# A change to a kernel

A Trainium2 kernel in Tile for eight cores. Each change is traced through the code before it is run; then its result is given, and at the end why.

## The inputs

From the reference program:

~~~python
kernel_name = 'mk_adaln_ffn_d1_seqx_r8_eb8bde'
~~~

The reference program's inputs, by name, type and shape, before any split over the cores:

~~~text
x: bfloat16 [128, 32, 256]
cond_2048: bfloat16 [128, 256]
L0_cond_W_ih: bfloat16 [256, 768]
L0_cond_W_hh: bfloat16 [256, 768]
L0_cond_b_ih: bfloat16 [768]
L0_cond_b_hh: bfloat16 [768]
L0_ffn_w_gate_up: bfloat16 [2048, 256]
L0_ffn_w_proj: bfloat16 [256, 1024]
~~~

## The kernel

This version passes the check below. Lines that stand in the diff are not repeated here, as marked.

~~~python
import concourse.bass as bass
import concourse.tile as tile
from concourse import mybir
F32 = mybir.dt.float32
BF = mybir.dt.bfloat16
ACTF = mybir.ActivationFunctionType
# ... lines 7 to 12 stand in the diff
        "x": (CORES, None, None),
        "cond_2048": (CORES, None),
        "L0_ffn_w_gate_up": (CORES, None),
        "L0_ffn_w_proj": (None, CORES),
    }
def kernel(tc, ins, outs):
    nc = tc.nc
    x, cond = ins["x"], ins["cond_2048"]
    w_ih, w_hh = ins["L0_cond_W_ih"], ins["L0_cond_W_hh"]
    b_ih, b_hh = ins["L0_cond_b_ih"], ins["L0_cond_b_hh"]
    w_gu, w_pj = ins["L0_ffn_w_gate_up"], ins["L0_ffn_w_proj"]
    out = outs[0]
# ... lines 25 to 68 stand in the diff
        )
        nc.sync.dma_start(
            out=wn[:, 8:12, :].rearrange("p (a g) e -> p a (g e)", a=2),
            in_=w_pj[:, :].rearrange("(a p) h -> p a h", p=128),
        )
        for c in range(1, 4):
            nc.sync.dma_start(out=xt[c][:], in_=xsrc(8 * c, 8))
        for i, (t0, n) in enumerate(groups):
            if n == 8:
                xtail[i] = xt[t0 // 8]
            else:
                xtail[i] = cp.tile([n * B, 256], BF, name=f"xtail{i}")
                nc.sync.dma_start(out=xtail[i][:], in_=xsrc(t0, n))
        nc.gpsimd.memset(ident[:], 0.0)
        nc.gpsimd.affine_select(
            out=ident[:], in_=ident[:], compare_op=ALU.not_equal, fill=1.0,
            base=0, pattern=[[-1, 128]], channel_multiplier=1,
# ... lines 86 to 95 stand in the diff
            base=-6, pattern=[[-1, 6]], channel_multiplier=1,
        )
        nc.gpsimd.affine_select(
# ... lines 99 to 119 stand in the diff
                replica_groups=group,
                shared_outs=[every[:]] + [r[:] for r in recv],
                sems=1 + len(groups),
# ... lines 123 to 200 stand in the diff
            live = [0]
# ... lines 202 to 327 stand in the diff
            def quant_transpose():
                p = pp.tile([128, 768], BF, name="g")
                w = wq[:].rearrange("p g e -> p (g e)")
                for k in range(2):
                    for a in range(2):
                        nc.tensor.transpose(p[:, k * 256 + a * 128 : k * 256 + a * 128 + 128],
# ... lines 334 to 426 stand in the diff
~~~

## The check

Each version is built for the chip and then run in the instruction-level simulator with its race detector on. The run must end, and the outputs must be finite and agree with the reference within bounds. A version can fail by a data race, a semaphore race, a deadlock, NaN or inf, wrong values, a read of memory that it has not written, or a refusal by the build. The simulator fills memory that was never written with NaN and refuses most reads of bytes that still belong to an earlier tile. Tile gives a tile its slot at its first write; tiles of one tag take their slots in the order in which the code first writes them, while other ready work may be reordered; a deadlock over slots is found when the kernel is built.

## Change 1, to the kernel above

~~~diff
--- before.py
+++ after.py
@@ -7,6 +7,7 @@
 ALU = mybir.AluOpType
 ET = mybir.EngineType
 B, T, D, H = 16, 32, 256, 1024
+EPS = 1.1920928955078125e-07
 CORES = ("core_a", "core_b", "hbm")
 def input_shard_spec():
     return {
@@ -25,44 +26,57 @@
     group = [list(range(8))]
     with (
         tc.sbuf_pool(name="const", bufs=1) as cp,
-        tc.sbuf_pool(name="work", bufs=3) as wp,
-        tc.psum_pool(name="psum", bufs=2) as pp,
+        tc.sbuf_pool(name="work", bufs=4) as wp,
+        tc.psum_pool(name="ring", bufs=1) as rp,
+        tc.psum_pool(name="psum", bufs=6) as pp,
     ):
         ident = cp.tile([128, 128], BF, name="ident")
         xt = [cp.tile([128, 256], BF, name=f"xt{c}") for c in range(4)]
-        xtail = {}
-        wih = cp.tile([128, 2, 768], BF, name="wih")
-        whh = cp.tile([128, 2, 768], BF, name="whh")
+        wih_rn = cp.tile([128, 2, 2, 256], BF, name="wih_rn")
+        wih_z = cp.tile([128, 2, 256], BF, name="wih_z")
+        whh_rn = cp.tile([128, 2, 2, 256], BF, name="whh_rn")
+        whh_z = cp.tile([128, 2, 256], BF, name="whh_z")
+        whv = cp.tile([128, 2, 2, 256], BF, name="whv")
         ct = cp.tile([B, 256], BF, name="ct")
         bias = cp.tile([12, 128], BF, name="bias")
         wn = cp.tile([128, 12, 64], BF, name="wn")
-        x2 = [cp.tile([128, 2, 128], BF, name=f"x2_{c}") for c in range(4)]
-        x4 = [cp.tile([128, 2, 128], BF, name=f"x4_{c}") for c in range(4)]
+        x2 = cp.tile([128, 2, T * B], BF, name="x2")
+        x4 = cp.tile([128, 2, T * B], BF, name="x4")
         hT = cp.tile([128, 2, T * B], BF, name="hT")
         h0 = cp.tile([128, 2, B], BF, name="h0")
         H0 = cp.tile([128, 2, B], BF, name="H0")
         wsend = cp.tile([128, 768], BF, name="wsend")
         every = cp.tile([128, 8, 768], BF, name="every")
-        tr = [cp.tile([128, 2, B, 2], F32, name=f"tr{i}") for i in range(2)]
         selz = cp.tile([12, 6], BF, name="selz")
         sel4 = cp.tile([12, 6], BF, name="sel4")
-        selR = cp.tile([12, 2, B], BF, name="selR")
-        selZ = cp.tile([12, 2, B], BF, name="selZ")
+        selRZ = cp.tile([12, 2, 2, B], BF, name="selRZ")
         selN = cp.tile([12, 2, B, 2], BF, name="selN")
+        tRZ = cp.tile([128, 2, 2, B], F32, name="tRZ")
+        tN = cp.tile([128, 2, B, 2], F32, name="tN")
+        tr = [cp.tile([128, 2, B, 2], F32, name=f"tr{i}") for i in range(2)]
         ones = cp.tile([128, 1], BF, name="ones")
         mhalf = cp.tile([128, 1], F32, name="mhalf")
         warm = cp.tile([128, 8], F32, name="warm")
         pieces = [(4 * i, 4, 4) for i in range(7)] + [(28, 2, 8), (30, 1, 8), (31, 1, 4)]
         groups = [(0, 8), (8, 8), (16, 8), (24, 6), (30, 2)]
         recv = [cp.tile([128, n, 256], BF, name=f"recv{i}") for i, (_, n) in enumerate(groups)]
+        xtail = {}
+        RZ = rp.tile([128, 8, 2, 2, B], F32, name="RZ")
+        Nb = rp.tile([128, 8, 2, B, 2], F32, name="Nb")
         def xsrc(t0, n):
             return x[:, t0 : t0 + n, :].rearrange("b t d -> t b d")
-        nc.sync.dma_start(out=xt[0][:], in_=xsrc(0, 8))
-        nc.scalar.dma_start(out=bias[0:6, :], in_=b_ih[:].rearrange("(m p) -> m p", p=128))
-        nc.scalar.dma_start(out=bias[6:12, :], in_=b_hh[:].rearrange("(m p) -> m p", p=128))
-        nc.sync.dma_start(out=wih[:], in_=w_ih[:, :].rearrange("(k p) n -> p k n", p=128))
-        nc.scalar.dma_start(out=ct[:], in_=cond[:, :])
-        nc.sync.dma_start(out=whh[:], in_=w_hh[:, :].rearrange("(k p) n -> p k n", p=128))
+        def wsrc(w, g):
+            return w[:, g * 256 : g * 256 + 256].rearrange("(k p) n -> p k n", p=128)
+        nc.gpsimd.dma_start(out=bias[0:6, :], in_=b_ih[:].rearrange("(m p) -> m p", p=128))
+        nc.gpsimd.dma_start(out=bias[6:12, :], in_=b_hh[:].rearrange("(m p) -> m p", p=128))
+        nc.gpsimd.dma_start(out=ct[:], in_=cond[:, :])
+        nc.sync.dma_start(out=wih_rn[:, :, 0, :], in_=wsrc(w_ih, 0))
+        nc.scalar.dma_start(out=xt[0][:], in_=xsrc(0, 8))
+        nc.sync.dma_start(out=wih_rn[:, :, 1, :], in_=wsrc(w_ih, 2))
+        nc.scalar.dma_start(out=whh_rn[:, :, 0, :], in_=wsrc(w_hh, 0))
+        nc.sync.dma_start(out=whh_rn[:, :, 1, :], in_=wsrc(w_hh, 2))
+        nc.scalar.dma_start(out=wih_z[:], in_=wsrc(w_ih, 1))
+        nc.sync.dma_start(out=whh_z[:], in_=wsrc(w_hh, 1))
         nc.sync.dma_start(
             out=wn[:, 0:8, :].rearrange("p (a g) e -> p a (g e)", a=2),
             in_=w_gu[:, :].rearrange("(a p) d -> p a d", p=128),
@@ -86,10 +100,10 @@
         )
         nc.vector.memset(warm[:], 0.0)
         nc.scalar.activation(out=warm[:], in_=warm[:], func=ACTF.Silu)
+        nc.vector.memset(ones[:], 1.0 / H)
+        nc.vector.memset(mhalf[:], -0.5)
         for i in range(2):
             nc.vector.memset(tr[i][:], 0.0)
-        nc.vector.memset(ones[:], 1.0)
-        nc.vector.memset(mhalf[:], -0.5)
         nc.gpsimd.memset(selz[:], 0.0)
         nc.gpsimd.affine_select(
             out=selz[:], in_=selz[:], compare_op=ALU.not_equal, fill=2.0,
@@ -99,21 +113,18 @@
             out=sel4[:], in_=selz[:], compare_op=ALU.not_equal, fill=4.0,
             base=0, pattern=[[-1, 6]], channel_multiplier=1,
         )
-        nc.gpsimd.tensor_copy(
+        nc.vector.tensor_copy(
             out=selN[:, :, :, 0], in_=selz[:, 4:6].unsqueeze(2).to_broadcast([12, 2, B])
         )
-        nc.gpsimd.tensor_copy(
+        nc.vector.tensor_copy(
             out=selN[:, :, :, 1], in_=sel4[:, 4:6].unsqueeze(2).to_broadcast([12, 2, B])
         )
         nc.gpsimd.affine_select(
-            out=selz[:], in_=selz[:], compare_op=ALU.not_equal, fill=2.0,
+            out=sel4[:], in_=selz[:], compare_op=ALU.not_equal, fill=2.0,
             base=0, pattern=[[-1, 6]], channel_multiplier=1,
         )
-        nc.gpsimd.tensor_copy(
-            out=selR[:], in_=selz[:, 0:2].unsqueeze(2).to_broadcast([12, 2, B])
-        )
-        nc.gpsimd.tensor_copy(
-            out=selZ[:], in_=selz[:, 2:4].unsqueeze(2).to_broadcast([12, 2, B])
+        nc.vector.tensor_copy(
+            out=selRZ[:].rearrange("p g m b -> p (g m) b"), in_=sel4[:, 0:4].unsqueeze(2).to_broadcast([12, 4, B])
         )
         with (
             tc.collective(
@@ -123,78 +134,50 @@
             ) as cc,
             tc.manual_schedule(engines={ET.PE, ET.Activation, ET.DVE, ET.Pool}),
         ):
-            mm = nc.tensor.matmul
+            def mm(o, lhsT, rhs, start=False):
+                nc.tensor.matmul(o, lhsT=lhsT, rhs=rhs, start=start, stop=False, skip_group_check=True)
+            pe_q, gi_q, act_q, dve_q, pool_q = [], [], [], [], []
             def x_transpose(c):
                 p = pp.tile([128, 2, 128], BF, name="g")
                 for k in range(2):
                     nc.tensor.transpose(p[:, k, :], xt[c][:, k * 128 : (k + 1) * 128], ident[:])
                 return p
-            def x_copy(c, p):
-                if c:
-                    nc.scalar.mul(out=x2[c][:], in_=p[:], mul=2.0)
-                else:
-                    nc.vector.tensor_scalar_mul(x2[c][:], p[:], 2.0)
-                nc.vector.tensor_scalar_mul(x4[c][:], p[:], 4.0)
-            Rt, Zt, Nt = {}, {}, {}
-            def gi_items(c):
+            def gi(g, t0, n):
+                ts = slice(t0 * B, (t0 + n) * B)
                 items = []
-                def openR():
-                    Rt[c // 2] = pp.tile([128, 16, 2, B], F32, name="r")
-                    mm(Rt[c // 2][:], lhsT=bias[:], rhs=selR[:].unsqueeze(1).to_broadcast([12, 16, 2, B]),
-                       start=True, stop=False, skip_group_check=True)
-                def openZ():
-                    Zt[c // 2] = pp.tile([128, 16, 2, B], F32, name="z")
-                    mm(Zt[c // 2][:], lhsT=bias[:], rhs=selZ[:].unsqueeze(1).to_broadcast([12, 16, 2, B]),
-                       start=True, stop=False, skip_group_check=True)
-                def openN():
-                    Nt[c] = pp.tile([128, 8, 2, B, 2], F32, name="n")
-                    mm(Nt[c][:].rearrange("p t m b s -> p t (m b s)"), lhsT=bias[:],
-                       rhs=selN[:].rearrange("p m b s -> p (m b s)").unsqueeze(1).to_broadcast([12, 8, 64]),
-                       start=True, stop=False, skip_group_check=True)
-                ts = slice(8 * (c % 2), 8 * (c % 2) + 8)
-                def one(g, m, k):
-                    lhsT = wih[:, k, g * 256 + m * 128 : g * 256 + m * 128 + 128]
-                    if g == 2:
-                        mm(Nt[c][:, :, m, :, 1], lhsT=lhsT, rhs=x4[c][:, k, :].rearrange("p (t b) -> p t b", b=B),
-                           start=False, stop=False, skip_group_check=True)
-                    else:
-                        dst = (Rt if g == 0 else Zt)[c // 2]
-                        mm(dst[:, ts, m, :], lhsT=lhsT, rhs=x2[c][:, k, :].rearrange("p (t b) -> p t b", b=B),
-                           start=False, stop=False, skip_group_check=True)
-                if c % 2 == 0:
-                    items.append((512, openR))
                 for m in range(2):
                     for k in range(2):
-                        items.append((128, lambda m=m, k=k: one(0, m, k)))
-                items.append((512, openN))
+                        def one(m=m, k=k):
+                            src = (x4 if g == 2 else x2)[:, k, ts].rearrange("p (t b) -> p t b", b=B)
+                            if g == 0:
+                                mm(RZ[:, t0 % 8 : t0 % 8 + n, 0, m, :], wih_rn[:, k, 0, m * 128 : m * 128 + 128], src)
+                            elif g == 2:
+                                mm(Nb[:, t0 % 8 : t0 % 8 + n, m, :, 1], wih_rn[:, k, 1, m * 128 : m * 128 + 128], src)
+                            else:
+                                mm(RZ[:, t0 % 8 : t0 % 8 + n, 1, m, :], wih_z[:, k, m * 128 : m * 128 + 128], src)
+                        items.append((max(32, n * B), one))
+                return items
+            def refill(g, t0):
+                if g == 2:
+                    o = Nb[:, t0 % 8 : t0 % 8 + 4].rearrange("p t m b s -> p t (m b s)")
+                    i = tN[:].rearrange("p m b s -> p (m b s)")
+                else:
+                    o = RZ[:, t0 % 8 : t0 % 8 + 4].rearrange("p t g m b -> p t (g m b)")
+                    i = tRZ[:].rearrange("p g m b -> p (g m b)")
+                nc.scalar.copy(o, i.unsqueeze(1).to_broadcast([128, 4, 64]))
+            def hr(t, w, v):
                 for m in range(2):
                     for k in range(2):
-                        items.append((128, lambda m=m, k=k: one(2, m, k)))
-                if c % 2 == 0:
-                    items.append((512, openZ))
+                        mm(RZ[:, t % 8, 0, m, :], w[:, k, 0, m * 128 : m * 128 + 128], v[:, k, :])
+            def hn(t, w, v):
                 for m in range(2):
                     for k in range(2):
-                        items.append((128, lambda m=m, k=k: one(1, m, k)))
-                return items
-            def wblk(g, m, k):
-                return whh[:, k, g * 256 + m * 128 : g * 256 + m * 128 + 128]
-            def hr(t, v):
-                for m in range(2):
-                    for k in range(2):
-                        mm(Rt[t // 16][:, t % 16, m, :], lhsT=wblk(0, m, k), rhs=v[:, k, :],
-                           start=False, stop=False, skip_group_check=True)
+                        mm(Nb[:, t % 8, m, :, :], w[:, k, 1, m * 128 : m * 128 + 128],
+                           v[:, k, :].unsqueeze(2).to_broadcast([128, B, 2]))
             def hz(t, v):
                 for m in range(2):
                     for k in range(2):
-                        mm(Zt[t // 16][:, t % 16, m, :], lhsT=wblk(1, m, k), rhs=v[:, k, :],
-                           start=False, stop=False, skip_group_check=True)
-            def hn(t, v):
-                for m in range(2):
-                    for k in range(2):
-                        mm(Nt[t // 8][:, t % 8, m, :, :], lhsT=wblk(2, m, k),
-                           rhs=v[:, k, :].unsqueeze(2).to_broadcast([128, B, 2]),
-                           start=False, stop=False, skip_group_check=True)
-            pe_q, gi_q, act_q, dve_q, pool_q = [], [], [], [], []
+                        mm(RZ[:, t % 8, 1, m, :], whh_z[:, k, m * 128 : m * 128 + 128], v[:, k, :])
             hm = [cp.tile([128, 8, n * B], BF, name=f"hm{i}") for i, (_, n) in enumerate(groups)]
             sq = [cp.tile([128, 8, n * B], BF, name=f"sq{i}") for i, (_, n) in enumerate(groups)]
             todo = [8 * n for _, n in groups]
@@ -202,126 +185,120 @@
             def unit(i, j0):
                 t0, n, nj = pieces[i]
                 nt = n * B
-                last = t0 == T - 1
                 gr = [q for q, (g0, gn) in enumerate(groups) if g0 <= t0 < g0 + gn][0]
                 off = (t0 - groups[gr][0]) * B
-                g = pp.tile([128, 2, nj, nt], F32, name="g")
-                first = True
-                for a in range(nj):
+                st = {}
+                def pe(a):
+                    if a == 0:
+                        st["g"] = pp.tile([128, 2, nj, nt], F32, name="g")
                     j = j0 + a
                     for s in range(2):
                         for k in range(2):
                             o = k * 256 + (j % 2) * 128
-                            rhs = Hlast[0][:, k, :] if last else hT[:, k, t0 * B : t0 * B + nt]
-                            mm(g[:, s, a, :], lhsT=every[:, 4 * s + j // 2, o : o + 128], rhs=rhs,
-                               start=first, stop=False, skip_group_check=True)
-                            first = False
+                            mm(st["g"][:, s, a, :], every[:, 4 * s + j // 2, o : o + 128], hT[:, k, t0 * B : t0 * B + nt],
+                               start=a == 0 and s == 0 and k == 0)
+                    if a == nj - 1:
+                        act_q.append((60 + nj * nt * 0.84, b))
                 def b():
                     sl = wp.tile([128, nj, nt], BF, name="sl")
-                    nc.scalar.activation(out=sl[:], in_=g[:, 0], func=ACTF.Silu, scale=0.5 if last else 1.0)
+                    nc.scalar.activation(out=sl[:], in_=st["g"][:, 0], func=ACTF.Silu, scale=0.5)
+                    hj = hm[gr][:, j0 : j0 + nj, off : off + nt]
                     def c():
-                        hj = hm[gr][:, j0 : j0 + nj, off : off + nt]
-                        if last:
-                            nc.vector.scalar_tensor_tensor(out=hj, in0=g[:, 1], scalar=0.5, in1=sl[:], op0=ALU.mult, op1=ALU.mult)
-                        else:
-                            nc.vector.tensor_mul(hj, sl[:], g[:, 1])
+                        nc.vector.tensor_mul(hj, sl[:], st["g"][:, 1])
                         live[0] -= 1
-                        def d():
-                            nc.gpsimd.tensor_mul(sq[gr][:, j0 : j0 + nj, off : off + nt], hj, hj)
-                            todo[gr] -= nj * n
-                            if gr == len(groups) - 1:
-                                if last:
-                                    pe_q.extend([(280, lambda j=j: proj(gr, j, 1), j == 0) for j in range(j0, j0 + nj)])
-                            elif todo[gr] == 0:
-                                pe_q[0:0] = [(280, lambda j=j: proj(gr, j, 1), j == 0) for j in range(8)]
-                        pool_q.append(d)
-                    dve_q.append((70 + nj * nt, c))
-                act_q.append(b)
+                    def d():
+                        nc.vector.tensor_mul(sq[gr][:, j0 : j0 + nj, off : off + nt], hj, hj)
+                        todo[gr] -= nj * n
+                        if todo[gr] == 0:
+                            pe_q[0:0] = [(288, lambda j=j: proj(gr, j), j == 0) for j in range(8)]
+                    dve_q.append((70 + nj * nt * 1.04, c))
+                    dve_q.append((70 + nj * nt * 0.52, d))
+                return [(4 * max(32, nt), lambda a=a: pe(a), a == 0) for a in range(nj)]
             po = {}
-            def proj(i, j0, nj):
+            def proj(i, j):
                 t0, n = groups[i]
                 nt = n * B
-                if j0 == 0:
+                if j == 0:
                     po[i] = pp.tile([128, 257], F32, name="g")
+                    for jj in range(8):
+                        mm(po[i][:nt, 256:257], sq[i][:, jj, :], ones[:], start=jj == 0)
                 p = po[i]
-                for j in range(j0, j0 + nj):
-                    mm(p[:nt, 0:256], lhsT=hm[i][:, j, :], rhs=every[:, j, 512:768],
-                       start=j == 0, stop=False, skip_group_check=True)
-                    mm(p[:nt, 256:257], lhsT=sq[i][:, j, :], rhs=ones[:], start=False, stop=False, skip_group_check=True)
-                if j0 + nj == 8:
+                mm(p[:nt, 0:256], hm[i][:, j, :], every[:, j, 512:768])
+                if j == 0:
+                    ms = wp.tile([128, 1], F32, name="ms")
+                    inv = wp.tile([128, 1], F32, name="inv")
+                    ot = wp.tile([128, 256], BF, name="ot")
+                    st = {"f": f"{i}"}
                     def e():
-                        ms = wp.tile([128, 1], F32, name="ms")
-                        nc.vector.tensor_scalar(out=ms[:nt], in0=p[:nt, 256:257], scalar1=1.0 / H,
-                                                scalar2=1.1920928955078125e-07, op0=ALU.mult, op1=ALU.add)
-                        inv = wp.tile([128, 1], F32, name="inv")
-                        def pw():
-                            nc.gpsimd.tensor_tensor(out=inv[:nt], in0=ms[:nt], in1=mhalf[:nt], op=ALU.pow)
-                            ot = wp.tile([128, 256], BF, name="ot")
-                            def f(h):
-                                cs = slice(128 * h, 128 * h + 128)
-                                nc.vector.scalar_tensor_tensor(out=ot[:nt, cs], in0=p[:nt, cs], scalar=inv[:nt],
-                                                               in1=xtail[i][:nt, cs], op0=ALU.mult, op1=ALU.add)
-                                if h:
-                                    live[0] -= 1
-                                    pool_q.append(lambda: send(i, ot))
-                            dve_q.append((260, lambda: f(0)))
-                            dve_q.append((260, lambda: f(1)))
-                        pool_q.append(pw)
+                        nc.vector.tensor_scalar_add(ms[:nt], p[:nt, 256:257], 4 * EPS)
+                        pool_q.append(lambda: nc.gpsimd.tensor_tensor(
+                            out=inv[:nt], in0=ms[:nt], in1=mhalf[:nt], op=ALU.pow))
+                    po[i, "v"] = (inv, ot)
                     dve_q.insert(0, (75, e))
+                if j == 7:
+                    inv, ot = po[i, "v"]
+                    def f(h):
+                        cs = slice(128 * h, 128 * h + 128)
+                        nc.vector.scalar_tensor_tensor(out=ot[:nt, cs], in0=p[:nt, cs], scalar=inv[:nt],
+                                                       in1=xtail[i][:nt, cs], op0=ALU.mult, op1=ALU.add)
+                        if h:
+                            live[0] -= 1
+                            pool_q.append(lambda: send(i, ot))
+                    dve_q.append((260, lambda: f(0)))
+                    dve_q.append((260, lambda: f(1)))
             def send(i, ot):
                 t0, n = groups[i]
                 nt = n * B
-                cc.remote_dma_broadcast_einops(recv[i][:], ot[:nt], remote_sem=cc.sems[1 + i], repeat="R (t b) f -> S (R b) t f", sizes={"t": n, "b": B})
+                cc.remote_dma_broadcast_einops(recv[i][:], ot[:nt], remote_sem=cc.sems[1 + i],
+                                               repeat="R (t b) f -> S (R b) t f", sizes={"t": n, "b": B})
                 cc.wait_inc(cc.sems[1 + i], 16, acquire=[recv[i][:]])
-                nc.sync.dma_start(
-                    out=out[:, t0 : t0 + n, :], in_=recv[i][:],
-                )
+                nc.sync.dma_start(out=out[:, t0 : t0 + n, :], in_=recv[i][:])
             def run_pe(budget):
                 while pe_q and budget > 0:
                     cost, f, need = pe_q[0]
-                    if need and live[0] >= 2:
+                    if need and live[0] >= 5:
                         break
                     pe_q.pop(0)
                     live[0] += need
                     f()
                     budget -= cost
-            def flush(q):
-                for _ in range(len(q)):
-                    q.pop(0)()
-            def flush_dve(budget):
-                while dve_q and budget > 0:
-                    cost, f = dve_q[0]
-                    if cost > budget:
-                        break
-                    dve_q.pop(0)
-                    f()
-                    budget -= cost
+            def flush(q, budget=None):
+                while q:
+                    if budget is not None:
+                        if q[0][0] > budget:
+                            break
+                        budget -= q[0][0]
+                        q.pop(0)[1]()
+                    else:
+                        q.pop(0)()
             asum = cp.tile([128, 12], F32, name="asum")
             sc = cp.tile([128, 12], BF, name="scl")
-            hf = cp.tile([128, 12], F32, name="hf")
+            hf = cp.tile([128, 2, 12], F32, name="hf")
             m1 = cp.tile([128, 12, 64], BF, name="m1")
             m2 = cp.tile([128, 12, 64], BF, name="m2")
             wq = cp.tile([128, 12, 64], BF, name="wq")
             qdone = []
             def quant_items():
+                qs = [slice(4 * i, 4 * i + 4) for i in range(3)]
+                def bc(v, q):
+                    return v[:, q].unsqueeze(2).to_broadcast([128, 4, 64])
                 def red(q):
                     nc.vector.tensor_reduce(out=asum[:, q], in_=wn[:, q], axis=mybir.AxisListType.X, op=ALU.add,
                                             apply_absolute_value=True)
                 def scales():
                     nc.vector.tensor_scalar(out=sc[:], in0=asum[:], scalar1=1.0 / 64, scalar2=1e-8, op0=ALU.mult, op1=ALU.max)
-                    nc.vector.tensor_scalar_mul(hf[:], sc[:], 0.5)
+                    nc.vector.tensor_scalar_mul(hf[:, 0], sc[:], 0.5)
+                    nc.vector.tensor_scalar_mul(hf[:, 1], sc[:], -0.5)
                 def cmp1(q):
-                    nc.vector.tensor_tensor(out=m1[:, q], in0=wn[:, q], in1=hf[:, q].unsqueeze(2).to_broadcast([128, 4, 64]), op=ALU.is_gt)
+                    nc.vector.tensor_tensor(out=m1[:, q], in0=wn[:, q], in1=bc(hf[:, 0], q), op=ALU.is_gt)
                 def cmp2(q):
-                    nc.vector.scalar_tensor_tensor(out=m2[:, q], in0=wn[:, q], scalar=-1.0,
-                                                   in1=hf[:, q].unsqueeze(2).to_broadcast([128, 4, 64]), op0=ALU.mult, op1=ALU.is_gt)
+                    nc.vector.tensor_tensor(out=m2[:, q], in0=wn[:, q], in1=bc(hf[:, 1], q), op=ALU.is_lt)
                     def pl():
                         nc.gpsimd.tensor_tensor(out=m1[:, q], in0=m1[:, q], in1=m2[:, q], op=ALU.subtract)
-                        nc.gpsimd.tensor_tensor(out=wq[:, q], in0=m1[:, q], in1=sc[:, q].unsqueeze(2).to_broadcast([128, 4, 64]), op=ALU.mult)
+                        nc.gpsimd.tensor_tensor(out=wq[:, q], in0=m1[:, q], in1=bc(sc, q), op=ALU.mult)
                         qdone.append(q)
                     pool_q.append(pl)
-                qs = [slice(4 * i, 4 * i + 4) for i in range(3)]
-                its = [(330, lambda q=q: red(q)) for q in qs] + [(160, scales)]
+                its = [(330, lambda q=q: red(q)) for q in qs] + [(200, scales)]
                 for q in qs:
                     its += [(330, lambda q=q: cmp1(q)), (330, lambda q=q: cmp2(q))]
                 return its
@@ -334,93 +311,108 @@
                                             w[:, a * 256 + k * 128 : a * 256 + k * 128 + 128], ident[:])
                 for a in range(2):
                     nc.tensor.transpose(p[:, 512 + a * 128 : 640 + a * 128], w[:, 512 + a * 128 : 640 + a * 128], ident[:])
-                def cp1():
-                    nc.scalar.copy(wsend[:, 0:384], p[:, 0:384])
-                    nc.scalar.copy(wsend[:, 384:768], p[:, 384:768])
-                act_q.append(cp1)
+                act_q.insert(0, (380, lambda: (nc.scalar.copy(wsend[:, 384:768], p[:, 384:768]), pool_q.append(wgather))))
+                act_q.insert(0, (380, lambda: nc.scalar.copy(wsend[:, 0:384], p[:, 0:384])))
             def wgather():
                 cc.remote_dma_broadcast_einops(every[:], wsend[:], remote_sem=cc.sems[0], repeat="R p f -> S p R f")
                 cc.wait_inc(cc.sems[0], 16, acquire=[every[:]])
+            mm(RZ[:].rearrange("p t g m b -> p t (g m b)"), bias[:],
+               selRZ[:].rearrange("p g m b -> p (g m b)").unsqueeze(1).to_broadcast([12, 8, 64]), start=True)
+            mm(Nb[:].rearrange("p t m b s -> p t (m b s)"), bias[:],
+               selN[:].rearrange("p m b s -> p (m b s)").unsqueeze(1).to_broadcast([12, 8, 64]), start=True)
             p0 = x_transpose(0)
-            x_copy(0, p0)
+            nc.vector.tensor_scalar_mul(x2[:, :, 0:32], p0[:, :, 0:32], 2.0)
+            nc.vector.tensor_scalar_mul(x4[:, :, 0:32], p0[:, :, 0:32], 4.0)
             pc = pp.tile([128, 2, B], BF, name="g")
             for k in range(2):
                 nc.tensor.transpose(pc[:, k, :], ct[:, k * 128 : (k + 1) * 128], ident[:B, :B])
             nc.vector.tensor_scalar_mul(H0[:], pc[:], 2.0)
             nc.vector.tensor_copy(h0[:], pc[:])
-            first = gi_items(0)
-            for cost, f in sorted(first, key=lambda cf: -cf[0]):
+            nc.vector.tensor_scalar_mul(x2[:, :, 32:128], p0[:, :, 32:128], 2.0)
+            nc.vector.tensor_scalar_mul(x4[:, :, 32:128], p0[:, :, 32:128], 4.0)
+            for _, f in gi(0, 0, 2) + gi(2, 0, 2):
                 f()
+            nc.gpsimd.tensor_scalar_mul(whv[:], whh_rn[:], 0.5)
             dve_q.extend(quant_items())
-            Hlast = [None]
             wt, queued = None, set()
             h_prev = h0[:]
             u = v = None
+            ob = lambda t: Nb[:, t % 8].rearrange("p m b s -> p (m b s)")
             for t in range(T):
+                Rt, Nt, Zt = RZ[:, t % 8, 0], Nb[:, t % 8], RZ[:, t % 8, 1]
+                trt = tr[t % 2]
                 if t == 0:
-                    hr(0, H0)
-                    hn(0, H0)
+                    hr(0, whh_rn, H0)
+                    hn(0, whh_rn, H0)
+                    for _, f in gi(1, 0, 2):
+                        f()
                     hz(0, H0)
                 else:
-                    hr(t, u)
-                    hn(t, u)
+                    hr(t, whh_rn, u)
+                    hn(t, whh_rn, u)
                     hz(t, Hs)
-                nc.scalar.activation(out=tr[t % 2][:, :, :, 1], in_=Rt[t // 16][:, t % 16], func=ACTF.Tanh, scale=0.25)
+                nc.scalar.activation(out=trt[:, :, :, 1], in_=Rt, func=ACTF.Tanh, scale=0.25)
                 if t:
-                    flush_dve(470)
-                    flush(pool_q)
-                s = wp.tile([128, 64], F32, name="s")
+                    flush(dve_q, 480)
                 nc.vector.tensor_tensor_scan(
-                    out=s[:], data0=tr[t % 2][:].rearrange("p m b s -> p (m b s)"),
-                    data1=Nt[t // 8][:, t % 8].rearrange("p m b s -> p (m b s)"),
-                    initial=0.0, op0=ALU.mult, op1=ALU.add)
+                    out=Nt.rearrange("p m b s -> p (m b s)"), data0=trt[:].rearrange("p m b s -> p (m b s)"),
+                    data1=Nt.rearrange("p m b s -> p (m b s)"), initial=0.0, op0=ALU.mult, op1=ALU.add)
                 tz = wp.tile([128, 2, B], F32, name="tz")
-                nc.scalar.activation(out=tz[:], in_=Zt[t // 16][:, t % 16], func=ACTF.Tanh, scale=0.25)
+                nc.scalar.activation(out=tz[:], in_=Zt, func=ACTF.Tanh, scale=0.25)
                 v = wp.tile([128, 2, B], BF, name="v")
                 nc.vector.scalar_tensor_tensor(out=v[:], in0=tz[:], scalar=1.0, in1=h_prev, op0=ALU.add, op1=ALU.mult)
-                n_ = wp.tile([128, 2, B], F32, name="n_")
-                nc.scalar.activation(
-                    out=n_[:], in_=s[:].rearrange("p (m b s) -> p m b s", m=2, s=2)[:, :, :, 1], func=ACTF.Tanh, scale=0.25)
+                if t:
+                    flush(dve_q, 210)
+                nc.scalar.activation(out=Nt[:, :, :, 1], in_=Nt[:, :, :, 1], func=ACTF.Tanh, scale=0.25)
                 u = wp.tile([128, 2, B], BF, name="u")
-                nc.vector.scalar_tensor_tensor(out=u[:], in0=tz[:], scalar=1.0, in1=n_[:], op0=ALU.subtract, op1=ALU.mult,
-                                               reverse0=True)
+                nc.vector.scalar_tensor_tensor(out=u[:], in0=tz[:], scalar=1.0, in1=Nt[:, :, :, 1], op0=ALU.subtract,
+                                               op1=ALU.mult, reverse0=True)
+                Hs = hT[:, :, t * B : (t + 1) * B]
+                nc.vector.scalar_tensor_tensor(out=Hs, in0=v[:], scalar=1.0 if t == 0 else 0.5, in1=u[:],
+                                               op0=ALU.mult, op1=ALU.add)
+                if t == 0:
+                    for _, f in gi(0, 2, 6) + gi(2, 2, 6) + gi(1, 2, 6):
+                        f()
+                    pt = pp.tile([128, 128], F32, name="g")
+                    mm(pt[:, 0:64], bias[:], selN[:].rearrange("p m b s -> p (m b s)"), start=True)
+                    mm(pt[:, 64:128], bias[:], selRZ[:].rearrange("p g m b -> p (g m b)"))
+                    act_q.append((160, lambda: nc.scalar.copy(tN[:].rearrange("p m b s -> p (m b s)"), pt[:, 0:64])))
+                    act_q.append((160, lambda: nc.scalar.copy(tRZ[:].rearrange("p g m b -> p (g m b)"), pt[:, 64:128])))
                 if 1 <= t <= 3:
-                    x_copy(t, x_transpose(t))
-                if t % 8 == 2 and t + 8 < T:
-                    gi_q.extend(gi_items(t // 8 + 1))
+                    p = x_transpose(t)
+                    cs = slice(t * 128, t * 128 + 128)
+                    act_q.append((300, lambda cs=cs, p=p: nc.scalar.mul(out=x2[:, :, cs], in_=p[:], mul=2.0)))
+                    act_q.append((300, lambda cs=cs, p=p: nc.scalar.mul(out=x4[:, :, cs], in_=p[:], mul=4.0)))
+                if t % 4 == 3 and 8 <= t + 5 < T:
+                    n0 = t + 5
+                    act_q.insert(0, (310, lambda n0=n0: (refill(2, n0), gi_q.extend(gi(2, n0, 4)))))
+                    act_q.insert(0, (310, lambda n0=n0: (refill(0, n0), gi_q.extend(gi(0, n0, 4) + gi(1, n0, 4)))))
                 if len(qdone) == 3 and wt is None:
                     wt = t
                     quant_transpose()
-                    pool_q.append(wgather)
                 for i, (t0, n, nj) in enumerate(pieces):
-                    if i not in queued and t >= t0 + n and wt is not None and t >= wt + 3:
+                    if i not in queued and t >= t0 + n and wt is not None and t >= wt + 5:
                         queued.add(i)
                         for j0 in range(0, 8, nj):
-                            pe_q.append((4 * nj * max(32, n * B), lambda i=i, j0=j0: unit(i, j0), True))
-                quota = -(-len(gi_q) // max(1, 7 - t % 8))
+                            pe_q.extend(unit(i, j0))
                 spent = 0
-                for _ in range(quota):
+                while gi_q and spent < 300:
                     cost, f = gi_q.pop(0)
                     f()
                     spent += cost
-                run_pe(1200 - spent)
-                flush(act_q)
+                run_pe((1000 if wt is None or t < wt + 8 else 1300) - spent)
+                flush(act_q, 620)
+                flush(pool_q)
                 if t + 1 < T:
-                    hr(t + 1, v)
-                    hn(t + 1, v)
-                Hs = wp.tile([128, 2, B], BF, name="Hs")
-                nc.vector.tensor_add(Hs[:], u[:], v[:])
-                if t + 1 < T:
-                    hdst = hT[:, :, t * B : (t + 1) * B]
-                    nc.gpsimd.tensor_scalar_mul(hdst, Hs[:], 0.5)
-                    h_prev = hdst
-            Hlast[0] = Hs
-            i = len(pieces) - 1
-            assert len(queued) == i
-            for j0 in range(0, 8, pieces[i][2]):
-                pe_q.append((0, lambda i=i, j0=j0: unit(i, j0), True))
+                    hr(t + 1, whh_rn if t == 0 else whv, v)
+                    hn(t + 1, whh_rn if t == 0 else whv, v)
+                h_prev = Hs
+            for i, (t0, n, nj) in enumerate(pieces):
+                if i not in queued:
+                    for j0 in range(0, 8, nj):
+                        pe_q.extend(unit(i, j0))
             while pe_q or act_q or dve_q or pool_q:
-                run_pe(600)
-                flush(act_q)
-                flush_dve(99999)
+                run_pe(1100)
+                flush(act_q, 1e9)
+                flush(dve_q, 1e9)
                 flush(pool_q)
~~~

### Trace

1. The hunks, in order.
   - `EPS` added.
   - Pools: `wp` goes to 4 bufs, new `rp` has 1, `pp` has 6. Weights are split into `wih_rn/wih_z/whh_rn/whh_z`, with new `whv`. `x2/x4` become single tiles. `RZ` and `Nb` are PSUM rings of 8 steps, with templates `tRZ/tN`.
   - Input DMAs are respread over Pool, SP and ACT.
   - `ones` becomes 1/H. The selector copies move to Vector, and `sel4` is rewritten.
   - `mm`, `gi`, `refill`, `hr/hn/hz` are rewritten on the rings.
   - `unit` and `proj` are split into items, with live limit 5 and budgeted queues.
   - Quantisation compares against `-hf`, and the gather is queued after the second copy.
   - The loop scans in place in PSUM, and `hT` holds 2h.

2. PSUM space. `RZ` is 8·2·2·16 fp32 = 512 words = 2048 bytes, one bank; `Nb` is 8·2·16·2 = 512 words, one bank. Tag `g` has 6 slots; its largest tile is 2·4·64 or 2·8·32 = 512 words, and `po` is 257. 2 + 6 = 8 banks, which is the whole of PSUM and fits.

3. Selectors. `selz` holds 2 at rows 6..11. `sel4` first gets 4 on the rows 0..5 diagonal, and `selN[...,1]` copies its columns 4:6. The later `out=sel4[:], in_=selz[:]` puts 2 there, and `selRZ` takes columns 0:4. The Pool overwrite after the Vector read is a tracked WAR. `selRZ` carries 2(b_ih+b_hh), as `selR` and `selZ` did.

4. Does accumulation onto `refill` data work? The Trainium skill's PSUM page says ACT writes leave has_written alone, and a matmul without `first_mm` adds where the bit is set. The opening `mm(RZ..., start=True)` and its `Nb` twin write all 512 columns on 128 partitions, so every bit is set. Every later matmul into those tensors has `start=False`, so nothing clears them. A nonzero seed therefore survives, and `gi`, `hr`, `hn`, `hz` add to it. The same holds after the in-place scan and tanh.

5. Templates. `pt[:, 0:64]` starts, clearing the bank's bits; `pt[:, 64:128]` finds its bits clear and overwrites. At t=0 `act_q` holds 160+160 against 620, so `tN` and `tRZ` are written in that trip, before the first refill at t=3.

6. Ring timing. At t=3, `n0=8`: slots 0..3 are refilled at the end of trip 3, after that trip's `u` read slot 3. `hr(t+1)` then goes to slot 4. The two refills cost 310+310 = 620, and `q[0][0] > budget` is false for both. Twelve `gi` items of 64 follow; five per trip (4·64 = 256 < 300, so a fifth runs) finish by t=6. Slot 0 receives `hr(8)` at the end of trip 7. At t=23, `n0=28`, finishing by t=26. At t=27, 32 is not below T.
   Steps 0..7 get `gi(.,0,2)` and `gi(.,2,6)` by trip 0, and x chunk 1 is copied at t=1 (600 of 620).

7. Can the 380-cost copies delay a refill? Quant items: reductions run at t=1,2,3, `scales` (200) in the 210 window of t=3, and comparisons at t=4..9. The third Pool item is emitted at the end of t=9, so `wt=10`. At t=10 one copy runs (240 < 380). At t=11 the refills are inserted ahead and fill 620. At t=12 the second copy runs and queues `wgather`, which `flush(pool_q)` emits that trip. Units begin at t=15, so `every` is acquired before its first read.

8. Scaling. At t=0, `v=(1+tz)h0` and Hs = v+u = 2h. Later `h_prev`=2h, so v doubles and Hs = 0.5v+u = 2h. `hr(t+1, whv, v)` halves v's part, and after t=0 `whh_rn` is used; both agree. Silu has `scale=0.5`; the up half stays doubled, so `hj` is 2×, the mean square 4×, eps `4 * EPS`, and `inv` half. The product is unchanged. 1/1024 is exact in bf16. For N, N0=2hn and N1=4xn+2hn, so the scan gives 4(xn+r·hn), scaled by 0.25 in tanh.

9. `proj` flags: the square-sum matmul with `jj==0` clears the bank over the nt partitions' quadrants; columns 0:256 then overwrite at j=0 and add afterwards. Column 256 is finished before any `p[:nt,0:256]` matmul. Its early read by `e` shares the bank with later PE writes, and Tile serialises same-bank accesses by two engines within a tensor.

10. Could `g` slots deadlock? Units and projections count in `live`, at most 5, against 6 slots, and earlier transposes are read by t=12. A projection inserted ahead of a half-issued unit may stop `run_pe`, but the other live tiles drain on ACT and Vector, so it restarts.

11. Could `sl`, 4 slots, be exceeded while `c` waits? By hand: t=20 emits b4,b5; t=21 emits c4 and starts projection 0; at t=24 and t=25 f(0) and f(1) use the 480 window alone, while b7,b8 and then b9,b10 are emitted, leaving four `sl` open. At t=26 c7 precedes b11: four again. At t=31 `f0` runs, then b15 makes 12..15: four. Unit 16 is refused because live is 5. The tail then drains Vector. A fifth never opens before a release.

12. Does `f` come before its `pow`? A `run_pe` of at most 1300 takes at most five 288-cost items, so j=0 and j=7 fall in different trips. `e` is at the front with cost 75, and `pow` is emitted in that trip's `flush(pool_q)`. `f` follows.

13. Group totals: group 3 is 48 = 2·4·4+8·2; group 4 is 16 = 8+8. Piece 9 enters after the loop through `if i not in queued`. All five sends are issued.

14. Operand rules: the scan has one PSUM input (`Nt`) and fp32 output; `u` has one PSUM input; ACT's in-place tanh is fp32. Pool touches only SBUF (`whv`, `pow`, quantisation). In-place reads and writes use identical patterns.

15. Weighing. No fault was followed to an end. The riskiest new access is the matmul accumulating onto `refill`'s ACT-written ring slots, closed by the `start=True` matmuls covering both banks with no later clear. Next is the `sl` count, which reaches four of four. The forecast is a pass.

Verdict before the run: it passes the check (chance of passing: 80 in 100).

### Result

The version passed the check.

## Why change 1 passed

A near version read memory that it had not written, or went out of bounds:

~~~text
concourse.bass_interp.WorkerFailure: Worker process crashed during simulation: 5 (exit code 1), 6 (exit code 1)
Worker 5 raised RuntimeError: Attempt to read data for sbuf tensor wsend_124 (id: 24) accessed memory that's partially uninitialized
(The other workers' errors are in this exception's `raised`, and on stderr.)
~~~

From that version to this one:

~~~diff
--- before.py
+++ after.py
@@ -312,5 +312,5 @@
                 for a in range(2):
                     nc.tensor.transpose(p[:, 512 + a * 128 : 640 + a * 128], w[:, 512 + a * 128 : 640 + a * 128], ident[:])
-                act_q.insert(0, (380, lambda: nc.scalar.copy(wsend[:, 384:768], p[:, 384:768])))
+                act_q.insert(0, (380, lambda: (nc.scalar.copy(wsend[:, 384:768], p[:, 384:768]), pool_q.append(wgather))))
                 act_q.insert(0, (380, lambda: nc.scalar.copy(wsend[:, 0:384], p[:, 0:384])))
             def wgather():
@@ -391,6 +391,4 @@
                     wt = t
                     quant_transpose()
-                if wt is not None and t == wt + 1:
-                    pool_q.append(wgather)
                 for i, (t0, n, nj) in enumerate(pieces):
                     if i not in queued and t >= t0 + n and wt is not None and t >= wt + 5:
~~~

The easiest place to break is the order between the two halves of `wsend` and the send that reads all of it. By hand, `qdone` is full at the end of trip 9, so `wt` is 10. In trip 10 the first 380-cost copy fits 620, and the second does not fit the 240 left. In trip 11 the two refills, 310 each, are inserted ahead and use the whole 620. `wsend[:, 384:768]` is therefore copied in trip 12.

The passing version appends `wgather` inside that copy's own lambda, so the send cannot be emitted before it. Tile orders an emitted read behind earlier writes; it cannot order it behind a write emitted later.

The near version appended it at `t == wt + 1`. That is trip 11, and `flush(pool_q)` emits it there, one trip early. The message names `wsend_124` as "partially uninitialized", which fits one half written; the unwritten half is likely columns 384 to 767.

The kernel before the change queued `wgather` in the `quant_transpose` trip, but its `flush(act_q)` had no budget and ran both copies in that trip. `pool_q` was flushed in the next.

The rule comes from the message, and the order from the code.

On a chip. No chip run of this version is shown, and a pass in the simulator leaves that open.

The trace in hindsight. The forecast was right. Step 7 decided it: "At t=12 the second copy runs and queues `wgather`". Its counts recompute: `wt` = 10, 240 left after the first copy, 620 used by refills in trip 11, copy in trip 12. The near run fits that schedule. Step 11's peak of four open `sl` tiles also recounts, with units numbered from 1. The pass settles for the simulator the open doubt on accumulating over ACT-written ring slots (step 4), and the build settles the one on slot deadlock (steps 10 and 11). No step needed a left-out line.

To carry over. When a change puts a budget on a queue of deferred emissions, check that each consumer is emitted after its last producer, by running the budget through the trips where other entries are inserted ahead.
